# A change to a kernel

A Trainium2 kernel in raw Bass. Each change is traced through the code before it is run; then its result is given, and at the end why.

## The inputs

From the reference program:

~~~python
kernel_name = 'mk_adaln_d1_jaxref_r8_110d16'
~~~

The reference program's inputs, by name, type and shape:

~~~text
L0_attn_x: float32 [1, 2048, 256]
L0_attn_W_cq: float32 [256, 128]
L0_attn_q_scale: float32 [128]
L0_attn_W_dq_nope: float32 [128, 2048]
L0_attn_W_dq_rope: float32 [128, 1024]
L0_attn_W_ckv: float32 [256, 64]
L0_attn_kv_scale: float32 [64]
L0_attn_W_dk_nope: float32 [64, 2048]
L0_attn_W_dv: float32 [64, 2048]
L0_attn_W_krope: float32 [256, 64]
L0_attn_W_o: float32 [2048, 256]
L0_ffn_wq_gate: int32 [704, 256]
L0_ffn_s_gate: float32 [704]
L0_ffn_wq_up: int32 [704, 256]
L0_ffn_s_up: float32 [704]
L0_ffn_wq_down: int32 [256, 704]
L0_ffn_s_down: float32 [256]
L0_c: float32 [1, 256]
L0_wmod: float32 [256, 1536]
~~~

## The kernel

This version passes the check below. Parts that the changes do not touch are left out, as marked.

~~~python
from contextlib import ExitStack
import numpy as np
import concourse.bass as bass
from concourse import mybir
F32 = mybir.dt.float32
F32R = mybir.dt.float32r
BF16 = mybir.dt.bfloat16
F16 = mybir.dt.float16
I32 = mybir.dt.int32
ALU = mybir.AluOpType
ACT = mybir.ActivationFunctionType
AX_X = mybir.AxisListType.X
P = 128
S = 2048
D = 256
DF = D // P
NH = 16
NOPE, ROPE, VD = 128, 64, 128
QR, KVR = 128, 64
HALF = ROPE // 2
HID, HIDP = 704, 768
HT = HIDP // P
ZERO_POINT = 128.0
NT = S // P
CH = 512
NC = S // CH
TPC = CH // P
RMS_EPS, LN_EPS = 1e-6, 1e-5
SCORE_SCALE = float((NOPE + ROPE) ** -0.5)
MASKED = -1e30
PSCALE = 1024.0
UNITS = [(i * P + P + CH - 1) // CH for i in range(NT)]
FIRST = [sum(UNITS[:i]) for i in range(NT)]
NU = sum(UNITS)
TILE_OF = [i for i in range(NT) for _ in range(UNITS[i])]
LEAD_S = 5
LEAD_E = 2
PSLOTS = 5
MAX_FIRST = True
assert NU % LEAD_S == 0 and NU % PSLOTS == 0
START = 6
QP_AFTER = {10: 0, 15: 1, 22: 2, 36: 3}
PV_AT = {7: (0, range(0, 2)), 9: (0, range(2, 4)),
         13: (1, range(0, 2)), 15: (1, range(2, 4)), 18: (1, range(4, 6)), 21: (1, range(6, 8)),
         25: (2, range(0, 3)), 28: (2, range(3, 6)), 32: (2, range(6, 9)), 36: (2, range(9, 12)),
         41: (3, range(0, 4)), 42: (3, range(4, 8)), 43: (3, range(8, 12)), 44: (3, range(12, 16))}
O_AFTER = {v: c for v, (c, blocks) in PV_AT.items() if blocks[-1] == TPC * c + TPC - 1}
SUMS_EARLY, SUMS_LATE = NU - LEAD_S, NU
def width(v):
    i = TILE_OF[v % NU]
    return min(CH, (i + 1) * P - (v % NU - FIRST[i]) * CH)
def chunk_of(v):
    return TILE_OF[v % NU] // TPC + NC * (v // NU)
def starts_chunk(v):
    return TILE_OF[v % NU] % TPC == 0 and v % NU == FIRST[TILE_OF[v % NU]]
def multi_before(v):
    return sum(1 for j in range(v + 1) if UNITS[TILE_OF[j % NU]] > 1)
MULTI = multi_before(NU - 1)
def bank_order():
    uses = [("q", c - NC) for c in range(NC)]
    for v in range(START + NU):
        uses.append(("t", v))
        if v >= START and v in QP_AFTER:
            uses.append(("q", QP_AFTER[v]))
    return uses
USES = bank_order()
BANK = {use: n % 2 for n, use in enumerate(USES)}
BEFORE = {use: USES[n - 2] for n, use in enumerate(USES) if n >= 2}
assert (NU + NC) % 2 == 0
def adaln_block(nc, x, w_cq, q_scale, w_qn, w_qr, w_ckv, kv_scale, w_kn, w_v, w_kr, w_o,
                wq_gate, s_gate, wq_up, s_up, wq_down, s_down, cond, w_mod,
                ident_in, mask_in, cos_q, sin_q, cos_k, sin_k, out):
    rl_dram = nc.dram_tensor("rl_scratch", [S], F32).ap()
    ot_dram = nc.dram_tensor("ot_scratch", [NH * KVR, S], F32).ap()
    with ExitStack() as whole:
        def alloc(ctx, name, shape, dt):
            return ctx.enter_context(nc.sbuf_tensor(name, shape, dt))
        def sem(name, ctx=whole):
            return ctx.enter_context(nc.semaphore(name))
        ident = alloc(whole, "ident", [P, P], F32)
        identb = alloc(whole, "identb", [P, P], BF16)
        maskb = alloc(whole, "maskb", [P, P], BF16)
        mod = alloc(whole, "mod", [P, 12], F32)
        eps = alloc(whole, "eps", [P, 2], F32)
        kvs = alloc(whole, "kvs", [KVR, 1], F32)
        SA, CA, GA, SB, CB, GB = (mod[:, 2 * k:2 * k + 2] for k in range(6))
        pv_done = sem("pv_done")
        o_taken = sem("o_taken")
        on_ready = sem("on_ready")
        att = ExitStack()
        k_hi = alloc(att, "k_hi", [P, S], F32R)
        k_lo = alloc(att, "k_lo", [P, S], F32R)
        nq_hi = alloc(att, "nq_hi", [P, S], F32R)
        nq_lo = alloc(att, "nq_lo", [P, S], F32R)
        vals = alloc(att, "vals", [P, NT, 2 * KVR], F16)
        wq_hi = alloc(att, "wq_hi", [P, NH + 2, P], F32R)
        wq_lo = alloc(att, "wq_lo", [P, NH + 2, P], F32R)
        lsum = alloc(att, "lsum", [P, NT, 4], F32)
        g = dict(locals())
        prepare(nc, g, alloc)
        attend(nc, g, alloc)
        att.close()
        finish(nc, g, alloc)
def prepare(nc, g, alloc):
    (x, w_cq, q_scale, w_qn, w_qr, w_ckv, kv_scale, w_kn, w_kr, cond, w_mod, ident_in, mask_in, cos_k, sin_k) = (
        g[k] for k in ("x", "w_cq", "q_scale", "w_qn", "w_qr", "w_ckv", "kv_scale", "w_kn", "w_kr", "cond",
                       "w_mod", "ident_in", "mask_in", "cos_k", "sin_k"))
    ident, identb, maskb, mod, eps, kvs = (g[k] for k in ("ident", "identb", "maskb", "mod", "eps", "kvs"))
    SA, CA = g["SA"], g["CA"]
    k_hi, k_lo, nq_hi, nq_lo, vals = (g[k] for k in ("k_hi", "k_lo", "nq_hi", "nq_lo", "vals"))
    wq_hi, wq_lo, lsum = g["wq_hi"], g["wq_lo"], g["lsum"]
    with ExitStack() as ctx:
        def sb(name, shape, dt=F32):
            return alloc(ctx, name, shape, dt)
        def sem(name):
            return ctx.enter_context(nc.semaphore(name))
# ... lines 117 to 150 left out
        banks = [ctx.enter_context(nc.psum_tensor(f"prep{b}", [P, CH], F32)) for b in range(8)]
# ... lines 152 to 181 left out
        def bank(job):
            return banks[index[job] % 8]
        def job_done(eng, job):
            eng.wait_ge(pe_done, index[job] + 1)
        def taken(eng, job):
            eng.wait_ge(freed[index[job] % 8], index[job] // 8 + 1)
        class Order:
            def __init__(self, eng, chain):
                self.eng, self.chain, self.count, self.last = eng, chain, {}, None
            def did(self, ins, signal=None):
                s = signal if signal is not None else self.chain
                self.count[id(s)] = self.count.get(id(s), 0) + 1
                ins.then_inc(s, 1)
                self.last = (s, self.count[id(s)])
            def own(self):
                self.eng.wait_ge(*self.last)
        def free(ins, job):
            ins.then_inc(freed[index[job] % 8], 1)
        block = ctx.enter_context(nc.Block())
        @block.sync
        def _(sp):
            sp.dma_start(ident[:, :], ident_in).then_inc(s_small, 16)
            sp.dma_start(mk32[:, :], mask_in).then_inc(s_small, 16)
            sp.dma_start(qs[:, :], q_scale.rearrange("(p a) -> p a", a=1)).then_inc(s_small, 16)
            sp.dma_start(kvs[:, :], kv_scale.rearrange("(p a) -> p a", a=1)).then_inc(s_small, 16)
            for k in range(2):
                sp.dma_start(cs[:, k:k + 1], cond[0, k * P:(k + 1) * P].rearrange("(p a) -> p a", a=1)).then_inc(s_small, 16)
            xv = x.rearrange("a (t p) d -> p (a t) d", p=P)
            for c in range(NC):
                sp.dma_start(xs[:, c * TPC:(c + 1) * TPC, :], xv[:, c * TPC:(c + 1) * TPC, :]).then_inc(s_x[c], 16)
            sp.dma_start(wm[:, :, :], w_mod.rearrange("(k p) n -> p k n", p=P)).then_inc(s_wm, 16)
        @block.gpsimd
        def _(pool):
            pool.dma_start(wkn[:, :, :], w_kn.rearrange("r (h n) -> r h n", h=NH)).then_inc(s_wqk, 16)
            pool.dma_start(wqn[:, :, :], w_qn.rearrange("r (h n) -> r h n", h=NH)).then_inc(s_wqk, 16)
            pool.dma_start(wqr[:, :, :, :], w_qr.rearrange("r (h i e) -> r h i e", h=NH, e=2)).then_inc(s_wqk, 16)
            pool.dma_start(wx[:, :, 0:QR], w_cq.rearrange("(k p) n -> p k n", p=P)).then_inc(s_wx, 16)
            pool.dma_start(wx[:, :, QR:QR + KVR], w_ckv.rearrange("(k p) n -> p k n", p=P)).then_inc(s_wx, 16)
            pool.dma_start(wkr[:, :, :], w_kr.rearrange("(k p) n -> p k n", p=P)).then_inc(s_wx, 16)
            pool.dma_start(ck[:, :, :], cos_k.rearrange("(t p) i -> p t i", p=P)).then_inc(s_tab, 16)
            pool.dma_start(sk[:, :, :], sin_k.rearrange("(t p) i -> p t i", p=P)).then_inc(s_tab, 16)
        @block.vector
        def _(dve):
            o = Order(dve, dve_chain)
            did, own = o.did, o.own
            dve.memset(eps[:, 0:1], LN_EPS).then_inc(g["pv_done"], 2)
            dve.memset(eps[:, 1:2], RMS_EPS).then_inc(g["o_taken"], 1)
            dve.memset(lsum[:, :, :], 0.0).then_inc(g["on_ready"], NC)
            did(dve.memset(wq_hi[:, NH:NH + 2, :].bitcast(mybir.dt.uint32), 0))
# ... lines 231 to 336 left out
        def _(act):
            act.wait_ge(s_small, 16 * 6)
            act.activation(sc[:, :], cs[:, :], ACT.Silu).then_inc(silu_ready, 1)
            for k in range(4):
                job_done(act, ("wqT", k))
                free(act.activation(wqT[:, 4 * k:4 * k + 4, :].rearrange("p h n -> p (h n)"),
                                    bank(("wqT", k))[:, :], ACT.Copy), ("wqT", k))
            for k in range(2):
                job_done(act, ("wkT", k))
                free(act.activation(wkT[:, 8 * k:8 * k + 8, :].rearrange("p h n -> p (h n)"),
                                    bank(("wkT", k))[:, :], ACT.Copy), ("wkT", k))
            act.wait_ge(var_ready, NT)
            act.activation(sd[:, :], mv[:, :, 1], ACT.Sqrt, bias=eps[:, 0:1]).then_inc(sd_ready, 1)
            act.wait_ge(mod_ready, 1)
            def take_z(c):
                for k in range(2):
                    job_done(act, ("z", c, k))
                    t = c * TPC + 2 * k
                    free(act.activation(z[:, t:t + 2, :].rearrange("p t n -> p (t n)"), bank(("z", c, k))[:, :],
                                        ACT.Copy), ("z", c, k))
            for c in range(NC):
                for f in range(DF):
                    job_done(act, ("xT", c, f))
                    if c >= 2:
                        act.wait_ge(h_split, 2 * (c - 2) + f + 1)
                    free(act.activation(h32[:, c % 2, f, :], bank(("xT", c, f))[:, :], ACT.Identity,
                                        bias=SA[:, f:f + 1], scale=CA[:, f:f + 1]), ("xT", c, f))
                if c:
                    take_z(c - 1)
            take_z(NC - 1)
            act.wait_ge(ss_ready, 1)
            act.activation(sdz[:, :, :].rearrange("p a t -> p (a t)"), ss[:, :, :].rearrange("p a t -> p (a t)"),
                           ACT.Sqrt, bias=eps[:, 1:2]).then_inc(sdz_ready, 1)
            for c in range(NC):
                for kind, hi in (("nT", nq_hi), ("kT", k_hi)):
                    job_done(act, (kind, c))
                    act.activation(hi[:, c * CH:(c + 1) * CH], bank((kind, c))[:, :], ACT.Copy).then_inc(hi_ready, 1)
        @block.tensor
        def _(pe):
            pe.wait_ge(s_small, 16 * 6)
            for n, job in enumerate(jobs):
# ... lines 378 to 409 left out
                elif kind == "z":
# ... lines 411 to 413 left out
                    for k in range(2):
                        tok = slice((2 * half + k) * P, (2 * half + k + 1) * P)
                        passes = [(a, w, f) for f in range(DF) for a, w in ((h_hi, wx_hi), (h_hi, wx_lo), (h_lo, wx_hi))]
                        for q, (a, w, f) in enumerate(passes):
                            last = pe.matmul(b[:, k * D:(k + 1) * D], a[:, c % 2, f, tok], w[:, f, :],
                                             start=(q == 0), stop=(q == len(passes) - 1))
                else:
                    c = job[1]
                    pe.wait_ge(nk_ready, c + 1)
                    src = nqn if kind == "nT" else kk
                    for k in range(TPC):
                        last = pe.transpose(b[:, k * P:(k + 1) * P], src[:, c * TPC + k, :], ident[:, :])
                last.then_inc(pe_done, 1)
def attend(nc, g, alloc):
    k_hi, k_lo, nq_hi, nq_lo, vals = (g[k] for k in ("k_hi", "k_lo", "nq_hi", "nq_lo", "vals"))
    wq_hi, wq_lo, lsum = g["wq_hi"], g["wq_lo"], g["lsum"]
    ident, identb, maskb = g["ident"], g["identb"], g["maskb"]
    cos_q, sin_q, rl_dram, ot_dram = g["cos_q"], g["sin_q"], g["rl_dram"], g["ot_dram"]
    pv_done, o_taken, on_ready = g["pv_done"], g["o_taken"], g["on_ready"]
    with ExitStack() as ctx:
        def sb(name, shape, dt=F32):
            return alloc(ctx, name, shape, dt)
        def sem(name):
            return ctx.enter_context(nc.semaphore(name))
# ... lines 438 to 444 left out
        zeros = sb("zeros", [P, CH])
        shared = [sb(f"shared{k}", [P, S]) for k in range(2)]
        rb, cosr = shared[0][0:KVR, :], shared[0]
        on, sinr = shared[1][0:KVR, :], shared[1]
        oraw = sb("oraw", [KVR, S])
        tmp = sb("tmp", [KVR, CH])
        prob = sb("prob", [P, PSLOTS, CH])
        pt = [[sb(f"pt{b}{part}", [P, n, CH], F16) for part in ("hi", "lo")] for b, n in ((0, 12), (1, 16))]
        mx = sb("mx", [P, NT, 4])
        nm = sb("nm", [P, NT])
        l = sb("l", [P, NT])
        rl = sb("rl", [P, 32])
        rlT = sb("rlT", [P, 32])
        sbank = [ctx.enter_context(nc.psum_tensor(f"scores{b}", [P, CH], F32)) for b in range(LEAD_S)]
        tbank = [ctx.enter_context(nc.psum_tensor(f"turned{b}", [P, CH], F32)) for b in range(2)]
        obank = ctx.enter_context(nc.psum_tensor("outputs", [P, CH], F32))
        s_tab = sem("s_tabq")
        wh_ready = sem("wh_ready")
        qp_done = sem("qp_done")
        q_taken = sem("q_taken")
        q_ready = sem("q_ready")
        pool_chain = sem("pool_chain")
        scored = sem("scored")
        unit_max = sem("unit_max")
        max_ready = sem("max_ready")
        exp_done = sem("exp_done")
        turned = sem("turned")
        hi_ready = sem("pthi_ready")
        lo_ready = sem("ptlo_ready")
        tmp_ready = sem("tmp_ready")
        l_chain = sem("l_chain")
        rl_ready = sem("rl_ready")
# ... lines 477 to 479 left out
        def after(h, per_head, k):
            return h * per_head + k
        def transposed(v, part):
            i, n = TILE_OF[v % NU], width(v) // P
            j0, r = (v % NU - FIRST[i]) * TPC, i % TPC
            return pt[(i // TPC) % 2][part][:, j0:j0 + n, r * P:(r + 1) * P]
        def turned_bank(v):
            return tbank[BANK[("t", v)]][:, 0:width(v)].rearrange("p (j q) -> p j q", q=P)
        ident_in = g["ident_in"]
        block = ctx.enter_context(nc.Block())
        @block.tensor
        def _(pe):
            def bank_free(h, use):
                kind, n = BEFORE[use]
                if kind == "t":
                    pe.wait_ge(lo_ready, after(h, NU, n + 1))
                else:
                    pe.wait_ge(q_taken, after(h, NC, NC + n + 1))
            def project(b, c):
                cols = slice(c * CH, (c + 1) * CH)
                pe.matmul(b[:, :], wh_hi[:, :], nq_hi[:, cols], start=True, stop=False)
                pe.matmul(b[:, :], wh_hi[:, :], nq_lo[:, cols], start=False, stop=False)
                pe.matmul(b[:, :], wh_lo[:, :], nq_hi[:, cols], start=False, stop=True).then_inc(qp_done, 1)
            def score(v):
                u, n = v % NU, width(v)
                i = TILE_OF[u]
                b, k0 = sbank[u % LEAD_S], (u - FIRST[i]) * CH
                q, k = slice(i * P, (i + 1) * P), slice(k0, k0 + n)
                pe.matmul(b[:, 0:n], q_hi[:, q], k_hi[:, k], start=True, stop=False)
                pe.matmul(b[:, 0:n], q_hi[:, q], k_lo[:, k], start=False, stop=False)
                if u == FIRST[i] + UNITS[i] - 1:
                    pe.matmul(b[:, n - P:n], identb[:, :], maskb[:, :], start=False, stop=False)
                pe.matmul(b[:, 0:n], q_lo[:, q], k_hi[:, k], start=False, stop=True).then_inc(scored, 1)
            def values(h, c, blocks):
                if blocks[0] == 0:
                    last = FIRST[TPC * c + 3] + UNITS[TPC * c + 3] - 1
                    pe.wait_ge(lo_ready, after(h, NU, last + 1))
                    pe.wait_ge(o_taken, after(h, NC, c + 1))
                for j in blocks:
                    q0 = max(0, j - TPC * c) * P
                    for part in range(2):
                        first, last = j == 0 and part == 0, j == TPC * c + TPC - 1 and part == 1
                        ins = pe.matmul(obank[:, q0:CH], vals[:, j, :], pt[c % 2][part][:, j, q0:CH],
                                        start=first, stop=last)
                        if last:
                            ins.then_inc(pv_done, 1)
            def step(h, v):
                if v >= START and v in PV_AT:
                    values(h, *PV_AT[v])
                pe.wait_ge(exp_done, after(h, NU, v + 1))
                bank_free(h, ("t", v))
                for k in range(width(v) // P):
                    ins = pe.transpose(tbank[BANK[("t", v)]][:, k * P:(k + 1) * P],
                                       prob[:, v % PSLOTS, k * P:(k + 1) * P], ident[:, :])
                ins.then_inc(turned, 1)
                if starts_chunk(v + LEAD_S):
                    pe.wait_ge(q_ready, after(h, NC, chunk_of(v + LEAD_S) + 1))
                score(v + LEAD_S)
                if v >= START and v in QP_AFTER:
                    c = QP_AFTER[v]
                    if c == 0:
                        pe.wait_ge(wh_ready, after(h, 1, 2))
                    bank_free(h, ("q", c))
                    project(tbank[BANK[("q", c)]], c)
            pe.wait_ge(wh_ready, 1)
            for c in range(NC):
                if c >= 2:
                    pe.wait_ge(q_taken, c - 1)
                project(tbank[c % 2], c)
            for v in range(LEAD_S):
                if starts_chunk(v):
                    pe.wait_ge(q_ready, chunk_of(v) + 1)
                score(v)
            for v in range(START):
                step(0, v)
            with pe.Fori(0, NH) as h:
                for v in range(START, START + NU):
                    step(h, v)
        @block.vector
        def _(dve):
            def maximum(h, v):
                i, n = TILE_OF[v % NU], width(v)
                k, b = v % NU - FIRST[i], sbank[v % LEAD_S][:, 0:n]
                dve.wait_ge(scored, after(h, NU, v + 1))
                if UNITS[i] == 1:
                    dve.tensor_reduce(nm[:, i:i + 1], b, AX_X, ALU.max, negate=True).then_inc(max_ready, 1)
                    return
                dve.tensor_reduce(mx[:, i, k:k + 1], b, AX_X, ALU.max).then_inc(unit_max, 1)
                if k == UNITS[i] - 1:
                    dve.wait_ge(unit_max, after(h, MULTI, multi_before(v)))
                    dve.tensor_reduce(nm[:, i:i + 1], mx[:, i, 0:UNITS[i]], AX_X, ALU.max,
                                      negate=True).then_inc(max_ready, 1)
            def low_parts(h, v):
                dve.wait_ge(hi_ready, after(h, NU, v + 1))
                dve.scalar_tensor_tensor(out=transposed(v, 1), in0=turned_bank(v), scalar=PSCALE,
                                         in1=transposed(v, 0), op0=ALU.mult, op1=ALU.subtract).then_inc(lo_ready, 1)
            def take_outputs(h, c):
                dve.wait_ge(on_ready, after(h, NC, c + 1))
                dve.wait_ge(tmp_ready, after(h, NC, c + 1))
                dve.scalar_tensor_tensor(out=oraw[:, c * CH:(c + 1) * CH], in0=obank[0:KVR, :], scalar=1.0 / PSCALE,
                                         in1=tmp[:, :], op0=ALU.mult, op1=ALU.add).then_inc(o_taken, 1)
            def step(h, v):
                if v == SUMS_EARLY:
                    dve.wait_ge(exp_done, after(h, NU, FIRST[12]))
                    dve.tensor_reduce(l[:, 0:12], lsum[:, 0:12, :], AX_X, ALU.add).then_inc(l_chain, 1)
                if MAX_FIRST:
                    maximum(h, v + LEAD_S)
                    low_parts(h, v)
                else:
                    low_parts(h, v)
                    maximum(h, v + LEAD_S)
                if v == SUMS_LATE:
                    dve.wait_ge(exp_done, after(h, NU, NU))
                    dve.tensor_reduce(l[:, 12:NT], lsum[:, 12:NT, :], AX_X, ALU.add).then_inc(l_chain, 1)
                    dve.wait_ge(l_chain, after(h, 3, 3))
                    dve.reciprocal(rl[:, 0:NT], l[:, :]).then_inc(l_chain, 1)
                    dve.wait_ge(l_chain, after(h, 3, 4))
                    dve.wait_ge(ot_stored, after(h, 16, 16))
                    dve.transpose(rlT[:, :], rl[:, :]).then_inc(rl_ready, 1)
                if v >= START and v in O_AFTER:
                    take_outputs(h, O_AFTER[v])
            dve.memset(rl[:, :], 0.0).then_inc(l_chain, 1)
            for v in range(LEAD_S):
                maximum(0, v)
            for v in range(START):
                step(0, v)
            with dve.Fori(0, NH) as h:
                for v in range(START, START + NU):
                    step(h, v)
        @block.scalar
        def _(act):
            def take_query(b, before):
                act.wait_ge(qp_done, before + 1)
                if not (isinstance(before, int) and before == 0):
                    act.wait_ge(q_ready, before)
                act.activation(y[:, :], b[:, :], ACT.Copy).then_inc(q_taken, 1)
            def exponentials(h, v):
                i, n = TILE_OF[v % NU], width(v)
                k = v % NU - FIRST[i]
                if k == 0:
                    act.wait_ge(max_ready, after(h, NT, i + 1 + NT * (v // NU)))
                act.activation(prob[:, v % PSLOTS, 0:n], sbank[v % LEAD_S][:, 0:n], ACT.Exp, bias=nm[:, i:i + 1],
                               accum_out=lsum[:, i, k:k + 1]).then_inc(exp_done, 1)
            def low_rows(h, c):
                act.wait_ge(pv_done, after(h, NC, 2 + c + 1))
                act.wait_ge(o_taken, after(h, NC, 1 + c))
                act.activation(tmp[:, :], obank[KVR:P, :], ACT.Copy, scale=1.0 / PSCALE).then_inc(tmp_ready, 1)
            def step(h, v):
                act.wait_ge(turned, after(h, NU, v + 1))
                if starts_chunk(v):
                    act.wait_ge(pv_done, after(h, NC, chunk_of(v) + 1))
                act.activation(transposed(v, 0), turned_bank(v), ACT.Copy, scale=PSCALE).then_inc(hi_ready, 1)
                if v >= START and v in QP_AFTER:
                    c = QP_AFTER[v]
                    take_query(tbank[BANK[("q", c)]], after(h, NC, NC + c))
                exponentials(h, v + LEAD_E)
                if v >= START and v in O_AFTER:
                    low_rows(h, O_AFTER[v])
            for c in range(NC):
                take_query(tbank[c % 2], c)
            for v in range(LEAD_E):
                exponentials(0, v)
            for v in range(START):
                step(0, v)
            with act.Fori(0, NH) as h:
                for v in range(START, START + NU):
                    step(h, v)
        @block.gpsimd
        def _(pool):
            def load_weights(h):
                pool.tensor_copy(wh_hi[:, :], wq_hi[:, h, :]).then_inc(pool_chain, 1)
                pool.tensor_copy(wh_lo[:, :], wq_lo[:, h, :]).then_inc(wh_ready, 1)
            def parts(c, taken, chain):
                cols = slice(c * CH, (c + 1) * CH)
                rot, e, o = slice(KVR, P), slice(KVR, KVR + HALF), slice(KVR + HALF, P)
                pool.wait_ge(q_taken, taken)
                pool.tensor_tensor(yc[rot, :], y[rot, :], cosr[rot, cols], ALU.mult).then_inc(pool_chain, 1)
                pool.wait_ge(pool_chain, chain + 1)
                pool.tensor_tensor(ys[e, :], y[o, :], sinr[o, cols], ALU.mult).then_inc(pool_chain, 1)
                pool.wait_ge(pool_chain, chain + 2)
                pool.tensor_tensor(ys[o, :], y[e, :], sinr[e, cols], ALU.mult).then_inc(pool_chain, 1)
                pool.wait_ge(pool_chain, chain + 3)
                pool.tensor_tensor(y[rot, :], yc[rot, :], ys[rot, :], ALU.add).then_inc(pool_chain, 1)
                pool.wait_ge(pool_chain, chain + 4)
                pool.tensor_tensor(q_hi[:, cols], y[:, :], zeros[:, :], ALU.add).then_inc(pool_chain, 1)
                pool.wait_ge(pool_chain, chain + 5)
                pool.tensor_tensor(q_lo[:, cols], y[:, :], q_hi[:, cols].bitcast(F32), ALU.subtract).then_inc(q_ready, 1)
            chain = 5 * NC + 1
            pool.memset(zeros[:, :], 0.0).then_inc(pool_chain, 1)
            load_weights(0)
            pool.wait_ge(s_tab, 32)
            for c in range(NC):
                parts(c, c + 1, 2 + 5 * c)
            load_weights(1)
            with pool.Fori(0, NH) as h:
                for c in range(NC):
                    parts(c, after(h, NC, NC + c + 1), after(h, chain, 3 + 5 * NC + 5 * c))
                load_weights(h + 2)
                pool.wait_ge(rb_loaded, after(h, 16, 16))
                for c in range(NC):
                    cols = slice(c * CH, (c + 1) * CH)
                    pool.wait_ge(o_taken, after(h, NC, 1 + c + 1))
                    pool.tensor_tensor(on[:, cols], oraw[:, cols], rb[:, cols], ALU.mult).then_inc(on_ready, 1)
        @block.sync
        def _(sp):
            sp.dma_start(cosr[KVR:P, :], cos_q).then_inc(s_tab, 16)
            sp.dma_start(sinr[KVR:P, :], sin_q).then_inc(s_tab, 16)
            sp.dma_start(rlT[:, :], ident_in[:, 0:32]).then_inc(ot_stored, 16)
            with sp.Fori(0, NH) as h:
                row = sp.snap(h * KVR)
                sp.wait_ge(rl_ready, after(h, 1, 1))
                for a in range(4):
                    sp.dma_start(rl_dram.rearrange("(t p) -> t p", p=P)[:, 32 * a:32 * a + 32],
                                 rlT[32 * a:32 * a + NT, :]).then_inc(rl_stored, 16)
                sp.wait_ge(rl_stored, after(h, 64, 64))
                sp.wait_ge(ot_stored, after(h, 16, 16))
                sp.dma_start(rb, rl_dram.rearrange("(a s) -> a s", a=1).to_broadcast([KVR, S])).then_inc(rb_loaded, 16)
                sp.wait_ge(on_ready, after(h, NC, 2 * NC))
                sp.dma_start(ot_dram[bass.ds(row, KVR), :], on).then_inc(ot_stored, 16)
            sp.wait_ge(ot_stored, 16 * (NH + 1))
def finish(nc, g, alloc):
    with ExitStack() as ctx:
        def sb(name, shape, dt=F32):
            return alloc(ctx, name, shape, dt)
        g["b_hi"] = sb("b_hi", [P, NH // 2, D], F32R)
        g["b_lo"] = sb("b_lo", [P, NH // 2, D], F32R)
        g["gu_hi"] = sb("gu_hi", [P, 2, DF, HIDP], F32R)
        g["gu_lo"] = sb("gu_lo", [P, 2, DF, HIDP], F32R)
        g["dn_hi"] = sb("dn_hi", [P, HT, D], F32R)
        g["dn_lo"] = sb("dn_lo", [P, HT, D], F32R)
        last_weights(nc, g, alloc)
        last_layers(nc, g, alloc)
def last_weights(nc, g, alloc):
    w_v, w_o, ident, kvs = g["w_v"], g["w_o"], g["ident"], g["kvs"]
# ... lines 714 to 716 left out
    with ExitStack() as ctx:
        def sb(name, shape, dt=F32):
            return alloc(ctx, name, shape, dt)
        def sem(name):
            return ctx.enter_context(nc.semaphore(name))
# ... lines 722 to 730 left out
        banks = [ctx.enter_context(nc.psum_tensor(f"lw{b}", [P, CH], F32)) for b in range(8)]
# ... lines 732 to 753 left out
        def _(sp):
            sp.dma_start(wv[:, :, :], w_v.rearrange("r (h n) -> r h n", h=NH)).then_inc(s_v, 16)
            sp.dma_start(wo[:, :, :], w_o.rearrange("(h n) m -> n h m", h=NH)).then_inc(s_o, 16)
            for a, wq in enumerate((g["wq_gate"], g["wq_up"])):
                sp.dma_start(wgi[:, a, 0:full, :], wq[0:full * P, :].rearrange("(m p) d -> p m d", p=P)).then_inc(s_i, 16)
                sp.dma_start(wgi[0:rest, a, full, :], wq[full * P:HID, :]).then_inc(s_i, 16)
        @block.gpsimd
        def _(pool):
            pool.dma_start(wdi[:, :, :], g["wq_down"].rearrange("(f p) n -> p f n", p=P)).then_inc(s_d, 16)
            for f in range(DF):
                pool.dma_start(sdn[:, f:f + 1], g["s_down"][f * P:(f + 1) * P].rearrange("(p a) -> p a", a=1)).then_inc(s_d, 16)
            for a, s in enumerate((g["s_gate"], g["s_up"])):
                for m in range(full):
                    pool.dma_start(sg[:, a, m:m + 1], s[m * P:(m + 1) * P].rearrange("(p a) -> p a", a=1)).then_inc(s_sg, 16)
                pool.dma_start(sg[0:rest, a, full:full + 1], s[full * P:HID].rearrange("(p a) -> p a", a=1)).then_inc(s_sg, 16)
        @block.vector
        def _(dve):
            dve.memset(wg[:, :, full, :], 0.0).then_inc(zeroed, 1)
            dve.memset(wd[:, :, HID:HIDP], 0.0).then_inc(zeroed, 1)
            dve.wait_ge(s_v, 16)
            dve.tensor_scalar(wv[:, :, :], wv[:, :, :], kvs[:, 0:1], None, ALU.mult).then_inc(wv_ready, 1)
            dve.wait_ge(s_i, 64)
            dve.wait_ge(s_sg, 16 * 2 * HT)
            dve.wait_ge(zeroed, 2)
            for a in range(2):
                for m in range(HT):
                    rows = P if m < full else rest
                    dve.tensor_scalar(wg[0:rows, a, m, :], wgi[0:rows, a, m, :], ZERO_POINT, sg[0:rows, a, m:m + 1],
                                      ALU.subtract, ALU.mult).then_inc(w_ready, 1)
            dve.wait_ge(s_d, 48)
            for f in range(DF):
                dve.tensor_scalar(wd[:, f, 0:HID], wdi[:, f, :], ZERO_POINT, sdn[:, f:f + 1],
                                  ALU.subtract, ALU.mult).then_inc(w_ready, 1)
            for n, job in enumerate(jobs):
                if job[0] == "vT":
                    continue
                hi, lo = dest[job]
                dve.wait_ge(hi_done, n - 1)
                dve.tensor_tensor(lo, banks[n % 8][:, 0:hi.shape[-1]], hi.bitcast(F32), ALU.subtract).then_inc(taken, 1)
        @block.scalar
        def _(act):
            for n, job in enumerate(jobs):
                act.wait_ge(pe_done, n + 1)
                if job[0] == "vT":
                    act.activation(wvT[:, 8 * n:8 * n + 8, :].rearrange("p h n -> p (h n)"), banks[n][:, :],
                                   ACT.Copy).then_inc(vt_taken, 1)
                else:
                    hi = dest[job][0]
                    act.activation(hi, banks[n % 8][:, 0:hi.shape[-1]], ACT.Copy).then_inc(hi_done, 1)
        @block.tensor
        def _(pe):
            for n, job in enumerate(jobs):
                b = banks[n % 8]
                if 8 <= n < 10:
                    pe.wait_ge(vt_taken, n - 7)
                elif n >= 10:
                    pe.wait_ge(taken, n - 9)
                if job[0] == "vT":
                    pe.wait_ge(wv_ready, 1)
                    for k in range(8):
                        last = pe.transpose(b[:, k * KVR:(k + 1) * KVR], wv[:, 8 * job[1] + k, :], ident[0:KVR, 0:KVR])
                elif job[0] == "B":
                    pe.wait_ge(vt_taken, 2)
                    pe.wait_ge(s_o, 16)
                    for k in range(4):
                        h = 4 * job[1] + k
                        r = (h % 2) * KVR
                        last = pe.matmul(b[r:r + KVR, (k // 2) * D:(k // 2 + 1) * D], wvT[:, h, :], wo[:, h, :],
                                         start=True, stop=True)
                elif job[0] == "gu":
                    _, a, f, k = job
                    pe.wait_ge(w_ready, HT * (a + 1))
                    for m in range(4 * k, min(4 * k + 4, HT)):
                        last = pe.transpose(b[:, (m - 4 * k) * P:(m - 4 * k + 1) * P], wg[:, a, m, f * P:(f + 1) * P],
                                            ident[:, :])
                else:
                    pe.wait_ge(w_ready, 2 * HT + DF)
                    for k in range(4):
                        m, f = 2 * job[1] + k // 2, k % 2
                        last = pe.transpose(b[:, k * P:(k + 1) * P], wd[:, f, m * P:(m + 1) * P], ident[:, :])
                last.then_inc(pe_done, 1)
def last_layers(nc, g, alloc):
    x, out, ot_dram, ident, eps = g["x"], g["out"], g["ot_dram"], g["ident"], g["eps"]
    GA, SB, CB, GB = g["GA"], g["SB"], g["CB"], g["GB"]
    b_hi, b_lo, gu_hi, gu_lo, dn_hi, dn_lo = (g[k] for k in ("b_hi", "b_lo", "gu_hi", "gu_lo", "dn_hi", "dn_lo"))
    NP = NH // 2
# ... lines 840 to 853 left out
    with ExitStack() as ctx:
        def sb(name, shape, dt=F32):
            return alloc(ctx, name, shape, dt)
        def sem(name):
            return ctx.enter_context(nc.semaphore(name))
# ... lines 859 to 865 left out
        banks = [ctx.enter_context(nc.psum_tensor(f"ll{b}", [P, CH], F32)) for b in range(8)]
# ... lines 867 to 871 left out
        with nc.Block() as block:
            @block.sync
            def _(sp):
                src = ot_dram.rearrange("(a p) s -> p a s", p=P)
                for c in range(NC):
                    if c >= 2:
                        sp.wait_ge(o_split, NP * (c - 1))
                    sp.dma_start(ot[:, c % 2, :, :], src[:, :, c * CH:(c + 1) * CH]).then_inc(s_ot[c], 16)
            @block.scalar
            def _(act):
                act.dma_start(xs[:, :, :], x.rearrange("a (t p) d -> p (a t) d", p=P)).then_inc(s_x, 16)
                for c in range(NC):
                    act.wait_ge(pair_used, NP * (c + 1))
                    if c >= 2:
                        act.wait_ge(y_turned, 2 * (c - 1))
                    for f in range(DF):
                        act.activation(yT[:, c % 2, f, :], banks[2 * (c % 2) + f][:, :], ACT.Copy,
                                       scale=GA[:, f:f + 1]).then_inc(y_ready, 1)
                act.wait_ge(mv_ready, NT)
                act.activation(sd[:, :], mv[:, :, 1], ACT.Sqrt, bias=eps[:, 0:1]).then_inc(sd2_ready, 1)
            @block.vector
            def _(dve):
                def residual(c):
                    for f in range(DF):
                        dve.wait_ge(y_turned, 2 * c + f + 1)
                        cols = xs[:, TPC * c:TPC * (c + 1), f * P:(f + 1) * P]
                        dve.tensor_tensor(cols, banks[4 + f][:, :].rearrange("p (t n) -> p t n", n=P), cols,
                                          ALU.add).then_inc(x1_ready, 1)
                    dve.wait_ge(x1_ready, 2 * (c + 1))
                    for t in range(TPC * c, TPC * (c + 1)):
                        dve.bn_stats(st[:, t, :], xs[:, t, :]).then_inc(st_ready, 1)
                    dve.wait_ge(st_ready, TPC * (c + 1))
                    for t in range(TPC * c, TPC * (c + 1)):
                        dve.bn_aggr(mv[:, t, :], st[:, t, :]).then_inc(mv_ready, 1)
                for c in range(NC):
                    dve.wait_ge(s_ot[c], 16)
                    for a in range(NP):
                        if c:
                            dve.wait_ge(pair_used, NP * (c - 1) + a + 1)
                        dve.tensor_copy(o_hi[:, a, :], ot[:, c % 2, a, :]).then_inc(hi_done, 1)
                        dve.wait_ge(hi_done, NP * c + a + 1)
                        dve.tensor_tensor(o_lo[:, a, :], ot[:, c % 2, a, :], o_hi[:, a, :].bitcast(F32),
                                          ALU.subtract).then_inc(o_split, 1)
                    if c == 0:
                        dve.wait_ge(s_x, 16)
                    else:
                        residual(c - 1)
                residual(NC - 1)
                dve.wait_ge(sd2_ready, 1)
                dve.reciprocal(rstd[:, :], sd[:, :]).then_inc(rstd_ready, 1)
            @block.tensor
            def _(pe):
                def turn(c):
                    for f in range(DF):
                        pe.wait_ge(y_ready, 2 * c + f + 1)
                        if c:
                            pe.wait_ge(x1_ready, 2 * (c - 1) + f + 1)
                        for k in range(TPC):
                            last = pe.transpose(banks[4 + f][:, k * P:(k + 1) * P],
                                                yT[:, c % 2, f, k * P:(k + 1) * P], ident[:, :])
                        last.then_inc(y_turned, 1)
                for c in range(NC):
                    if c >= 2:
                        pe.wait_ge(y_ready, 2 * (c - 1))
                    for a in range(NP):
                        pe.wait_ge(o_split, NP * c + a + 1)
                        for q, (w, o) in enumerate(((b_hi, o_hi), (b_hi, o_lo), (b_lo, o_hi))):
                            for f in range(DF):
                                last = pe.matmul(banks[2 * (c % 2) + f][:, :], w[:, a, f * P:(f + 1) * P], o[:, a, :],
                                                 start=(a == 0 and q == 0), stop=(a == NP - 1 and q == 2))
                        last.then_inc(pair_used, 1)
                    if c:
                        turn(c - 1)
                turn(NC - 1)
# ... lines 946 to 958 left out
        with nc.Block() as block:
            @block.sync
            def _(sp):
                for c in range(NC):
                    sp.wait_ge(o_added, 2 * (c + 1))
                    sp.dma_start(out[0, c * CH:(c + 1) * CH, :].rearrange("(t p) d -> p t d", p=P),
                                 res[:, c % 2, :, :]).then_inc(stored[c], 16)
                for c in range(NC):
                    sp.wait_ge(stored[c], 16)
# ... lines 968 to 1011 left out
            def _(act):
                for e in events:
                    kind, c = e[0], e[1]
                    if kind == "T":
                        for f in range(DF):
                            act.wait_ge(t_done, 2 * c + f + 1)
                            if c:
                                act.wait_ge(h_split, 2 * (c - 1) + f + 1)
                            act.activation(h32[:, f, :], banks[4 + f][:, :], ACT.Identity, bias=SB[:, f:f + 1],
                                           scale=CB[:, f:f + 1]).then_inc(t_taken, 1)
                    elif kind == "GU":
                        n = HT * c + e[2]
                        act.wait_ge(gu_done, n + 1)
                        if n >= 2:
                            act.wait_ge(prod_done, n - 1)
                        act.activation(sl[:, n % 2, :], banks[2 * (n % 2)][:, :], ACT.Silu).then_inc(silu_done, 1)
                    elif kind == "DN" and e[2] == HT - 1:
                        act.wait_ge(dn_done, HT * (c + 1))
                        if c:
                            act.wait_ge(o_turned, 2 * c)
                        for f in range(DF):
                            act.activation(fT[:, f, :], banks[6 + f][:, :], ACT.Copy, scale=GB[:, f:f + 1]).then_inc(f_taken, 1)
            @block.tensor
            def _(pe):
# ... lines 1036 to 1083 left out
_INS = ["L0_attn_x", "L0_attn_W_cq", "L0_attn_q_scale", "L0_attn_W_dq_nope", "L0_attn_W_dq_rope", "L0_attn_W_ckv",
# ... lines 1085 to 1100 left out
def kernel(**inputs):
# ... lines 1102 to 1106 left out
    for name, a in given.items():
        arrays[f"in_{name}_dram"] = a
        args.append(nc.dram_tensor(f"in_{name}_dram", a.shape, mybir.dt.from_np(a.dtype), kind="ExternalInput").ap())
    out = nc.dram_tensor("out_dram", (1, S, D), F32, kind="ExternalOutput").ap()
# ... lines 1111 to 1114 left out
~~~

## The check

Each version is built for the chip and then run in the instruction-level simulator with its race detector on. The run must end, and the outputs must be finite and agree with the reference within bounds. A version can fail by a data race, a semaphore race, a deadlock, NaN or inf, wrong values, a read of memory that it has not written, or a refusal by the build. The simulator fills memory that was never written with NaN and refuses most reads of bytes that still belong to an earlier tile. The race detector takes semaphore waits and drains, with what follows from them, as order. Queue order serves between TensorE's matmuls and transposes, except in the row-tile case below; on another engine it does not order a compute instruction's write after an earlier compute instruction's read, whatever the distance. It also counts as data races, when nothing orders them, two engines on one PSUM bank and 32-partition quadrant, reads included; two matmuls from different row tiles of one tiling mode into one bank and quadrant; and two Pool instructions in which different Q7 cores both read or both write the same 16 partitions, the cores being counted from each operand's start partition. A wait on an engine's compute instruction covers its earlier compute instructions. Most reads of SBUF or PSUM bytes last written under another tensor's name are refused, padding included.

## Change 1, to the kernel above

~~~diff
--- before.py
+++ after.py
@@ -33,18 +33,14 @@
 FIRST = [sum(UNITS[:i]) for i in range(NT)]
 NU = sum(UNITS)
 TILE_OF = [i for i in range(NT) for _ in range(UNITS[i])]
-LEAD_S = 5
-LEAD_E = 2
-PSLOTS = 5
-MAX_FIRST = True
-assert NU % LEAD_S == 0 and NU % PSLOTS == 0
+SBANKS = 5
+WBANKS = 3
+LEAD_S = 6
+LEAD_E = 3
+assert NU % SBANKS == 0
 START = 6
-QP_AFTER = {10: 0, 15: 1, 22: 2, 36: 3}
-PV_AT = {7: (0, range(0, 2)), 9: (0, range(2, 4)),
-         13: (1, range(0, 2)), 15: (1, range(2, 4)), 18: (1, range(4, 6)), 21: (1, range(6, 8)),
-         25: (2, range(0, 3)), 28: (2, range(3, 6)), 32: (2, range(6, 9)), 36: (2, range(9, 12)),
-         41: (3, range(0, 4)), 42: (3, range(4, 8)), 43: (3, range(8, 12)), 44: (3, range(12, 16))}
-O_AFTER = {v: c for v, (c, blocks) in PV_AT.items() if blocks[-1] == TPC * c + TPC - 1}
+QP_AFTER = {11: 0, 25: 1, 33: 2, 41: 3}
+PV_BEFORE = {7: 0, 20: 1, 31: 2, 42: 3}
 SUMS_EARLY, SUMS_LATE = NU - LEAD_S, NU
 def width(v):
     i = TILE_OF[v % NU]
@@ -59,14 +55,17 @@
 def bank_order():
     uses = [("q", c - NC) for c in range(NC)]
     for v in range(START + NU):
+        if v >= START and v in PV_BEFORE:
+            uses.append(("o", PV_BEFORE[v]))
         uses.append(("t", v))
         if v >= START and v in QP_AFTER:
             uses.append(("q", QP_AFTER[v]))
     return uses
 USES = bank_order()
-BANK = {use: n % 2 for n, use in enumerate(USES)}
-BEFORE = {use: USES[n - 2] for n, use in enumerate(USES) if n >= 2}
-assert (NU + NC) % 2 == 0
+BANK = {use: n % WBANKS for n, use in enumerate(USES)}
+BEFORE = {use: USES[n - WBANKS] for n, use in enumerate(USES) if n >= WBANKS}
+assert (NU + 2 * NC) % WBANKS == 0
+assert all(USES[-k] == ("t", START + NU - k) for k in range(1, WBANKS + 1))
 def adaln_block(nc, x, w_cq, q_scale, w_qn, w_qr, w_ckv, kv_scale, w_kn, w_v, w_kr, w_o,
                 wq_gate, s_gate, wq_up, s_up, wq_down, s_down, cond, w_mod,
                 ident_in, mask_in, cos_q, sin_q, cos_k, sin_k, out):
@@ -448,16 +447,15 @@
         on, sinr = shared[1][0:KVR, :], shared[1]
         oraw = sb("oraw", [KVR, S])
         tmp = sb("tmp", [KVR, CH])
-        prob = sb("prob", [P, PSLOTS, CH])
+        prob = sb("prob", [P, SBANKS, CH])
         pt = [[sb(f"pt{b}{part}", [P, n, CH], F16) for part in ("hi", "lo")] for b, n in ((0, 12), (1, 16))]
         mx = sb("mx", [P, NT, 4])
         nm = sb("nm", [P, NT])
         l = sb("l", [P, NT])
         rl = sb("rl", [P, 32])
         rlT = sb("rlT", [P, 32])
-        sbank = [ctx.enter_context(nc.psum_tensor(f"scores{b}", [P, CH], F32)) for b in range(LEAD_S)]
-        tbank = [ctx.enter_context(nc.psum_tensor(f"turned{b}", [P, CH], F32)) for b in range(2)]
-        obank = ctx.enter_context(nc.psum_tensor("outputs", [P, CH], F32))
+        sbank = [ctx.enter_context(nc.psum_tensor(f"scores{b}", [P, CH], F32)) for b in range(SBANKS)]
+        wbank = [ctx.enter_context(nc.psum_tensor(f"work{b}", [P, CH], F32)) for b in range(WBANKS)]
         s_tab = sem("s_tabq")
         wh_ready = sem("wh_ready")
         qp_done = sem("qp_done")
@@ -484,7 +482,9 @@
             j0, r = (v % NU - FIRST[i]) * TPC, i % TPC
             return pt[(i // TPC) % 2][part][:, j0:j0 + n, r * P:(r + 1) * P]
         def turned_bank(v):
-            return tbank[BANK[("t", v)]][:, 0:width(v)].rearrange("p (j q) -> p j q", q=P)
+            return wbank[BANK[("t", v)]][:, 0:width(v)].rearrange("p (j q) -> p j q", q=P)
+        def outputs(c):
+            return wbank[BANK[("o", c)]]
         ident_in = g["ident_in"]
         block = ctx.enter_context(nc.Block())
         @block.tensor
@@ -493,63 +493,61 @@
                 kind, n = BEFORE[use]
                 if kind == "t":
                     pe.wait_ge(lo_ready, after(h, NU, n + 1))
+                elif kind == "q":
+                    pe.wait_ge(q_taken, after(h, NC, NC + n + 1))
                 else:
-                    pe.wait_ge(q_taken, after(h, NC, NC + n + 1))
+                    pe.wait_ge(o_taken, after(h, NC, 1 + n + 1))
             def project(b, c):
                 cols = slice(c * CH, (c + 1) * CH)
                 pe.matmul(b[:, :], wh_hi[:, :], nq_hi[:, cols], start=True, stop=False)
                 pe.matmul(b[:, :], wh_hi[:, :], nq_lo[:, cols], start=False, stop=False)
                 pe.matmul(b[:, :], wh_lo[:, :], nq_hi[:, cols], start=False, stop=True).then_inc(qp_done, 1)
-            def score(v):
+            def score(h, v):
                 u, n = v % NU, width(v)
                 i = TILE_OF[u]
-                b, k0 = sbank[u % LEAD_S], (u - FIRST[i]) * CH
+                if starts_chunk(v):
+                    pe.wait_ge(q_ready, after(h, NC, chunk_of(v) + 1))
+                if v >= SBANKS:
+                    pe.wait_ge(exp_done, after(h, NU, v - SBANKS + 1))
+                b, k0 = sbank[u % SBANKS], (u - FIRST[i]) * CH
                 q, k = slice(i * P, (i + 1) * P), slice(k0, k0 + n)
                 pe.matmul(b[:, 0:n], q_hi[:, q], k_hi[:, k], start=True, stop=False)
                 pe.matmul(b[:, 0:n], q_hi[:, q], k_lo[:, k], start=False, stop=False)
                 if u == FIRST[i] + UNITS[i] - 1:
                     pe.matmul(b[:, n - P:n], identb[:, :], maskb[:, :], start=False, stop=False)
                 pe.matmul(b[:, 0:n], q_lo[:, q], k_hi[:, k], start=False, stop=True).then_inc(scored, 1)
-            def values(h, c, blocks):
-                if blocks[0] == 0:
-                    last = FIRST[TPC * c + 3] + UNITS[TPC * c + 3] - 1
-                    pe.wait_ge(lo_ready, after(h, NU, last + 1))
-                    pe.wait_ge(o_taken, after(h, NC, c + 1))
-                for j in blocks:
+            def values(h, c):
+                last = FIRST[TPC * c + 3] + UNITS[TPC * c + 3] - 1
+                pe.wait_ge(lo_ready, after(h, NU, last + 1))
+                bank_free(h, ("o", c))
+                for j in range(TPC * (c + 1)):
                     q0 = max(0, j - TPC * c) * P
                     for part in range(2):
-                        first, last = j == 0 and part == 0, j == TPC * c + TPC - 1 and part == 1
-                        ins = pe.matmul(obank[:, q0:CH], vals[:, j, :], pt[c % 2][part][:, j, q0:CH],
-                                        start=first, stop=last)
-                        if last:
-                            ins.then_inc(pv_done, 1)
+                        ins = pe.matmul(outputs(c)[:, q0:CH], vals[:, j, :], pt[c % 2][part][:, j, q0:CH],
+                                        start=(j == 0 and part == 0), stop=(j == TPC * c + TPC - 1 and part == 1))
+                ins.then_inc(pv_done, 1)
             def step(h, v):
-                if v >= START and v in PV_AT:
-                    values(h, *PV_AT[v])
-                pe.wait_ge(exp_done, after(h, NU, v + 1))
+                if v >= START and v in PV_BEFORE:
+                    values(h, PV_BEFORE[v])
                 bank_free(h, ("t", v))
                 for k in range(width(v) // P):
-                    ins = pe.transpose(tbank[BANK[("t", v)]][:, k * P:(k + 1) * P],
-                                       prob[:, v % PSLOTS, k * P:(k + 1) * P], ident[:, :])
+                    ins = pe.transpose(wbank[BANK[("t", v)]][:, k * P:(k + 1) * P],
+                                       prob[:, v % SBANKS, k * P:(k + 1) * P], ident[:, :])
                 ins.then_inc(turned, 1)
-                if starts_chunk(v + LEAD_S):
-                    pe.wait_ge(q_ready, after(h, NC, chunk_of(v + LEAD_S) + 1))
-                score(v + LEAD_S)
+                score(h, v + LEAD_S)
                 if v >= START and v in QP_AFTER:
                     c = QP_AFTER[v]
                     if c == 0:
                         pe.wait_ge(wh_ready, after(h, 1, 2))
                     bank_free(h, ("q", c))
-                    project(tbank[BANK[("q", c)]], c)
+                    project(wbank[BANK[("q", c)]], c)
             pe.wait_ge(wh_ready, 1)
             for c in range(NC):
-                if c >= 2:
-                    pe.wait_ge(q_taken, c - 1)
-                project(tbank[c % 2], c)
+                if c >= WBANKS:
+                    pe.wait_ge(q_taken, c - WBANKS + 1)
+                project(wbank[c % WBANKS], c)
             for v in range(LEAD_S):
-                if starts_chunk(v):
-                    pe.wait_ge(q_ready, chunk_of(v) + 1)
-                score(v)
+                score(0, v)
             for v in range(START):
                 step(0, v)
             with pe.Fori(0, NH) as h:
@@ -559,7 +557,7 @@
         def _(dve):
             def maximum(h, v):
                 i, n = TILE_OF[v % NU], width(v)
-                k, b = v % NU - FIRST[i], sbank[v % LEAD_S][:, 0:n]
+                k, b = v % NU - FIRST[i], sbank[v % SBANKS][:, 0:n]
                 dve.wait_ge(scored, after(h, NU, v + 1))
                 if UNITS[i] == 1:
                     dve.tensor_reduce(nm[:, i:i + 1], b, AX_X, ALU.max, negate=True).then_inc(max_ready, 1)
@@ -576,18 +574,14 @@
             def take_outputs(h, c):
                 dve.wait_ge(on_ready, after(h, NC, c + 1))
                 dve.wait_ge(tmp_ready, after(h, NC, c + 1))
-                dve.scalar_tensor_tensor(out=oraw[:, c * CH:(c + 1) * CH], in0=obank[0:KVR, :], scalar=1.0 / PSCALE,
+                dve.scalar_tensor_tensor(out=oraw[:, c * CH:(c + 1) * CH], in0=outputs(c)[0:KVR, :], scalar=1.0 / PSCALE,
                                          in1=tmp[:, :], op0=ALU.mult, op1=ALU.add).then_inc(o_taken, 1)
             def step(h, v):
                 if v == SUMS_EARLY:
                     dve.wait_ge(exp_done, after(h, NU, FIRST[12]))
                     dve.tensor_reduce(l[:, 0:12], lsum[:, 0:12, :], AX_X, ALU.add).then_inc(l_chain, 1)
-                if MAX_FIRST:
-                    maximum(h, v + LEAD_S)
-                    low_parts(h, v)
-                else:
-                    low_parts(h, v)
-                    maximum(h, v + LEAD_S)
+                maximum(h, v + LEAD_S)
+                low_parts(h, v)
                 if v == SUMS_LATE:
                     dve.wait_ge(exp_done, after(h, NU, NU))
                     dve.tensor_reduce(l[:, 12:NT], lsum[:, 12:NT, :], AX_X, ALU.add).then_inc(l_chain, 1)
@@ -596,8 +590,8 @@
                     dve.wait_ge(l_chain, after(h, 3, 4))
                     dve.wait_ge(ot_stored, after(h, 16, 16))
                     dve.transpose(rlT[:, :], rl[:, :]).then_inc(rl_ready, 1)
-                if v >= START and v in O_AFTER:
-                    take_outputs(h, O_AFTER[v])
+                if v >= START and v in PV_BEFORE:
+                    take_outputs(h, PV_BEFORE[v])
             dve.memset(rl[:, :], 0.0).then_inc(l_chain, 1)
             for v in range(LEAD_S):
                 maximum(0, v)
@@ -618,12 +612,12 @@
                 k = v % NU - FIRST[i]
                 if k == 0:
                     act.wait_ge(max_ready, after(h, NT, i + 1 + NT * (v // NU)))
-                act.activation(prob[:, v % PSLOTS, 0:n], sbank[v % LEAD_S][:, 0:n], ACT.Exp, bias=nm[:, i:i + 1],
+                act.activation(prob[:, v % SBANKS, 0:n], sbank[v % SBANKS][:, 0:n], ACT.Exp, bias=nm[:, i:i + 1],
                                accum_out=lsum[:, i, k:k + 1]).then_inc(exp_done, 1)
             def low_rows(h, c):
                 act.wait_ge(pv_done, after(h, NC, 2 + c + 1))
                 act.wait_ge(o_taken, after(h, NC, 1 + c))
-                act.activation(tmp[:, :], obank[KVR:P, :], ACT.Copy, scale=1.0 / PSCALE).then_inc(tmp_ready, 1)
+                act.activation(tmp[:, :], outputs(c)[KVR:P, :], ACT.Copy, scale=1.0 / PSCALE).then_inc(tmp_ready, 1)
             def step(h, v):
                 act.wait_ge(turned, after(h, NU, v + 1))
                 if starts_chunk(v):
@@ -631,12 +625,12 @@
                 act.activation(transposed(v, 0), turned_bank(v), ACT.Copy, scale=PSCALE).then_inc(hi_ready, 1)
                 if v >= START and v in QP_AFTER:
                     c = QP_AFTER[v]
-                    take_query(tbank[BANK[("q", c)]], after(h, NC, NC + c))
+                    take_query(wbank[BANK[("q", c)]], after(h, NC, NC + c))
+                if v >= START and v in PV_BEFORE:
+                    low_rows(h, PV_BEFORE[v])
                 exponentials(h, v + LEAD_E)
-                if v >= START and v in O_AFTER:
-                    low_rows(h, O_AFTER[v])
             for c in range(NC):
-                take_query(tbank[c % 2], c)
+                take_query(wbank[c % WBANKS], c)
             for v in range(LEAD_E):
                 exponentials(0, v)
             for v in range(START):
~~~

### Trace

1. The hunks, in order.
- Constants: `SBANKS = 5`, `WBANKS = 3`, `LEAD_S = 6`, `LEAD_E = 3`. `PV_BEFORE` replaces the split `PV_AT`, and `QP_AFTER` moves to 11, 25, 33, 41.
- `bank_order` gains "o" uses, and banks rotate modulo 3.
- `prob` has SBANKS slots. PSUM is `scores0..4` and `work0..2`.
- `turned_bank` and `outputs(c)` index `wbank`.
- PE: `bank_free` gets an "o" arm. `score` takes h, waits on `q_ready` and on `exp_done`. `values` runs whole. `step` loses its `exp_done` wait. The prologue projects into three banks.
- DVE: maxima index by SBANKS, and outputs come from `outputs(c)` after `PV_BEFORE` steps.
- ACT: `low_rows` moves before `exponentials`, with three banks in the prologue.

2. Constants. UNITS is 1×4, 2×4, 3×4, 4×4, so NU = 40. FIRST = 0,1,2,3,4,6,8,10,12,15,18,21,24,28,32,36. 40 % 5 = 0 and 48 % 3 = 0. The last uses are t43, t44, t45, so both asserts hold. PSUM is 5 + 3 = 8 banks of 2 KiB, which is exactly the space. `prob` keeps five slots.

3. The use table, index → bank:
- q-4..q-1 are 0..3 (banks 0,1,2,0). t0..t5 are 4..9 (1,2,0,1,2,0).
- t6 is 10 (b1), o0 11 (b2), t7 12 (b0), t9 14 (b2), t11 16, q0 17 (b2), t14 20.
- o1 is 26 (b2), t20 27, t22 29, t25 32, q1 33 (b0).
- o2 is 39 (b0), t33 42, q2 43 (b1), t41 51 (b0), q3 52 (b1), o3 53 (b2).
- t42 is 54 (b0), t43 55 (b1), t44 56 (b2), t45 57 (b0).

Does the second head find the same predecessors? t6 is on b1 with BEFORE t3, so it waits `lo_ready` 40h+4. At h=1 that is 44, unit 43, on b1. o0 waits for t4 or t44 (b2), and t7 for t5 or t45 (b0). The wrap matches.

4. Are the "o" and "q" waits exact? `o_taken` starts at 1 from prepare. t9 follows o0 and waits `4h + 2`, which is take_outputs(0) of head h. t22 follows o1 (4h+3), t33 follows o2 (4h+4), t44 follows o3 (4h+5). For q, t0 follows q-3 and waits `q_taken` 2, t1 waits 3, t2 waits 4. In the loop t14 after q0 waits 4h+5, and t43 after q3 waits 4h+8. Project 3 in the prologue reuses bank 0 with `q_taken >= 1`. All are the last reader of their bank.

5. PSUM sharing in a work bank. For t: PE, then ACT (`turned`), then DVE (`hi_ready`), then PE (`lo_ready`). For o: PE, ACT through `pv_done` 4h+2+c+1 (seeded 2), DVE through `tmp_ready`, PE through `o_taken`. The two readers of an outputs bank are serial, and no pair of engines meets in a bank unordered.

Does sharing hurt accumulation? The `values` group is issued whole between uses. Its first matmul has j=0, q0=0, start=True over all 512 columns. By the Trainium skill's PSUM page, that clears the bank's written bits and overwrites, so earlier transposes leave nothing behind. No other group opens there before the last `values` matmul.

6. Removed wait: `pe.wait_ge(exp_done, after(h, NU, v + 1))` before transposing `prob[v % SBANKS]`. Who orders it now? score(v+5), issued in step v-1, waits exp_done ≥ v+1. For v=0, score(0,5) in the prologue waits exp_done 1. For v=6 of the next head, step 45's score(51) waited 40h+47, exactly exponentials(46). Every read is covered on the waiting queue itself.

7. Score bank reuse. score(v) overwrites the bank of v-5 and waits exp_done v-4, so exponentials(v-5) is complete. That exponential followed `max_ready` for its whole tile, so the DVE maximum has read too. The `if v >= SBANKS` test skips only v=0..4, which are fresh banks.

8. prob overwrite. ACT step v writes slot (v+3)%5, last holding v-2. ACT has waited `turned` v+1, past transpose v-2. The prologue writes slots 0..2, and steps 0 and 1 write 3 and 4, all fresh.

9. Can the deeper lead deadlock? Prologue: PE issues scores 0..4 and waits for exp 0. DVE maximum(0) needs only scored 1. ACT first finishes four take_query calls, which Pool serves, then exp 0, so score 5 goes.

Steady state: PE step v needs exp(v+1), which is in ACT step v-2. If v+1 opens a four-unit tile, its max needs unit v+4, scored in PE step v-2 and reduced in DVE step v-2. Everything required is two steps old. DVE step v does maximum(v+6) before low_parts(v). PE step v needs at most lo(v-1): at v=42, t42 needs t41, whose hi and low follow `turned` 41 and score 47, both issued before. q3 waits on t39, o3 on t40, and t44 on DVE step 42. No cycle appears.

10. ACT order: `low_rows` now precedes `exponentials`. PE issues values(c) before transpose v, so `pv_done` is reached before `turned` v. It also waits o_taken 4h+1+c. At v=7 that is the previous head's step 42. At v=20 it is DVE step 7, which needs on_ready 4h+1 from Pool for head h-1. That needs `rb_loaded`, hence `rl_ready` from DVE step 40 of head h-1. All lie behind, and Pool's next `parts` comes after.

11. pt reuse and readiness. values(0) at 7 needs lo 3, values(1) at 20 needs lo 11, values(2) at 31 needs lo 23, values(3) at 42 needs lo 39. All are issued earlier. ACT opens chunk 2 (v=12) after PV0 at 7, chunk 3 (24) after PV1 at 20, chunk 4 (40) after PV2 at 31, chunk 5 (44) after PV3 at 42. `pv_done` wait chunk+1 with seed 2 means chunk-2 is complete. No PV comes after its reopening step.

12. q buffers. q0 is projected at 11, after score 17, and old chunk 0 was last scored as unit 3. q1 at 25 is past unit 11, q2 at 33 past 23. q3 at 41 is past unit 39, scored at step 33. Pool writes q after `q_taken`, which follows those PE reads. First uses: score 40 at step 34, score 44 at step 38, score 52 at the next head's step 6 (wait 4h+7), and chunk 3 at the next head's step 18. `y` is guarded by `q_ready`. Weights are reloaded only after q_taken 4h+8.

13. Statistics. `SUMS_EARLY` = 34 reads lsum 0..11, then maximum(40) in the same step raises `max_ready`. ACT's exponentials(40) at step 37 waits for that, so the old sums are read before overwriting. At 40, exp_done 40 is ACT step 36, and lsum 12..15 are next written at next head's step 21. `multi_before` goes through 51 consistently: 0..11 precede the loop, and 12..51 are in it.

14. New operands keep the engines and shapes of the old ones. Lines 438–444 and 477–479 are left out, but changed names appear in no printed leftover use. Part of `kernel` is unseen too.

15. Weighing. No fault was found. The riskiest access is PE's read of `prob` after its direct wait was dropped, closed by `pe.wait_ge(exp_done, after(h, NU, v - SBANKS + 1))` in the score one step earlier. Next is the outputs bank in the rotation, closed by `pe.wait_ge(o_taken, after(h, NC, 1 + n + 1))`. The forecast is a pass.

Verdict before the run: it passes the check (chance of passing: 93 in 100).

### Result

The version passed the check.

## Why change 1 passed

A near version deadlocked:

~~~text
DeadlockException: Deadlock detected!
simulate(): machine quiescent with 23 timeline(s) still parked — deadlock:
  core 0 I-1032: parked on SemWait { wait: SyncWait { sync_type: semaphore, id: 148, ant_name: Some("ptlo_ready"), wait_mode: sem_ge_reg, wait_value: None, wait_reg: Some("PE_tmp_1012") }, receive_overhead_ns: 29 }
  core 0 I-1537: parked on SemWait { wait: SyncWait { sync_type: semaphore, id: 149, ant_name: Some("tmp_ready"), wait_mode: sem_ge_reg, wait_value: None, wait_reg: Some("DVE_tmp_1533") }, receive_overhead_ns: 7 }
[cut]
~~~

From that version to this one (the hunks that bear on the fault; 12 others are left out):

~~~diff
--- before.py
+++ after.py
@@ -34,16 +34,12 @@
 NU = sum(UNITS)
 TILE_OF = [i for i in range(NT) for _ in range(UNITS[i])]
-LEAD_S = 5
+SBANKS = 5
+WBANKS = 3
+LEAD_S = 6
 LEAD_E = 3
-PSLOTS = 5
-MAX_FIRST = True
-assert NU % LEAD_S == 0 and NU % PSLOTS == 0
+assert NU % SBANKS == 0
 START = 6
-QP_AFTER = {10: 0, 15: 1, 22: 2, 36: 3}
-PV_AT = {7: (0, range(0, 2)), 9: (0, range(2, 4)),
-         13: (1, range(0, 2)), 15: (1, range(2, 4)), 18: (1, range(4, 6)), 21: (1, range(6, 8)),
-         25: (2, range(0, 3)), 28: (2, range(3, 6)), 32: (2, range(6, 9)), 36: (2, range(9, 12)),
-         41: (3, range(0, 4)), 42: (3, range(4, 8)), 43: (3, range(8, 12)), 44: (3, range(12, 16))}
-O_AFTER = {v: c for v, (c, blocks) in PV_AT.items() if blocks[-1] == TPC * c + TPC - 1}
+QP_AFTER = {11: 0, 25: 1, 33: 2, 41: 3}
+PV_BEFORE = {7: 0, 20: 1, 31: 2, 42: 3}
 SUMS_EARLY, SUMS_LATE = NU - LEAD_S, NU
 def width(v):
@@ -583,10 +581,6 @@
                     dve.wait_ge(exp_done, after(h, NU, FIRST[12]))
                     dve.tensor_reduce(l[:, 0:12], lsum[:, 0:12, :], AX_X, ALU.add).then_inc(l_chain, 1)
-                if MAX_FIRST:
-                    maximum(h, v + LEAD_S)
-                    low_parts(h, v)
-                else:
-                    low_parts(h, v)
-                    maximum(h, v + LEAD_S)
+                maximum(h, v + LEAD_S)
+                low_parts(h, v)
                 if v == SUMS_LATE:
                     dve.wait_ge(exp_done, after(h, NU, NU))
@@ -597,6 +591,6 @@
                     dve.wait_ge(ot_stored, after(h, 16, 16))
                     dve.transpose(rlT[:, :], rl[:, :]).then_inc(rl_ready, 1)
-                if v >= START and v in O_AFTER:
-                    take_outputs(h, O_AFTER[v])
+                if v >= START and v in PV_BEFORE:
+                    take_outputs(h, PV_BEFORE[v])
             dve.memset(rl[:, :], 0.0).then_inc(l_chain, 1)
             for v in range(LEAD_S):
@@ -632,10 +626,10 @@
                 if v >= START and v in QP_AFTER:
                     c = QP_AFTER[v]
-                    take_query(tbank[BANK[("q", c)]], after(h, NC, NC + c))
+                    take_query(wbank[BANK[("q", c)]], after(h, NC, NC + c))
+                if v >= START and v in PV_BEFORE:
+                    low_rows(h, PV_BEFORE[v])
                 exponentials(h, v + LEAD_E)
-                if v >= START and v in O_AFTER:
-                    low_rows(h, O_AFTER[v])
             for c in range(NC):
-                take_query(tbank[c % 2], c)
+                take_query(wbank[c % WBANKS], c)
             for v in range(LEAD_E):
                 exponentials(0, v)
~~~

The weak point is ACT and DVE meeting around one output chunk.

In the near version, ACT step 21 runs `exponentials(h, v + LEAD_E)` for unit 24 before `low_rows`. Unit 24 opens tile 12, which has four units, so it waits for the maximum that includes unit 27. With `LEAD_S = 5`, `maximum(27)` belongs to DVE step 22. DVE step 21 ends in `take_outputs`, parked on `tmp_ready`, which only `low_rows` of ACT step 21 raises. That closes the cycle.

The message shows DVE on `tmp_ready`. PE on `ptlo_ready` is likely step 23, whose bank was last used by t22, and `low_parts(22)` cannot run. The step numbers are derived; the message prints none.

The passing version calls `low_rows(h, PV_BEFORE[v])` before `exponentials`, so `tmp_ready` no longer depends on a later maximum. `LEAD_S = 6` also puts `maximum(v+6)` ahead of `take_outputs(v)`. The output steps 7, 20, 31 and 42 meet exponentials 10, 23, 34 and 45, none opening a four-unit tile. Each protection alone is not run.

The earlier passing kernel had `LEAD_E = 2`: at step 21 it ran unit 23, which waits for no maximum.

The deciding rule comes from the code: each engine issues its stream in order and stops at its wait.

On a chip. No chip run of this version is shown, and a pass in the simulator leaves that open.

The trace in hindsight. The forecast was right. Step 9 comes nearest: it counts that a four-unit tile needs unit v+4 and that DVE reduced it in step v-2. It never sets `take_outputs` waiting on `tmp_ready` against the exponential's wait. Step 10 sees that `low_rows` "now precedes `exponentials`" but tests only `pv_done` and `o_taken`, not what the old order would block.

Step 9 is false in "Everything required is two steps old": t42 needs `lo_ready` of t41, one step old, as its own later sentence says. The other counts hold on recount.

Step 15 ranks the `prob` read as riskiest; its wait is sound, but the near failure lay elsewhere. Step 14 partly rests on left-out lines. The pass settles the doubt about the deeper leads.

To carry over. When an exponential lead grows in a pipeline where it waits for a whole tile's maximum, compare the last unit of that tile with the maxima DVE issues before its next wait on ACT, and check whether ACT signals that wait before or after the exponential.
